# A change to a kernel

A Trainium2 kernel in Tile for eight cores. Each change is traced through the code before it is run; then its result is given, and at the end why.

## The inputs

From the reference program:

~~~python
kernel_name = 'mk_flamingo_gated_d1_seqx_r2_4d1db9'
~~~

The reference program's inputs, by name, type and shape, before any split over the cores:

~~~text
x: bfloat16 [8, 512, 512]
ctx_1024: bfloat16 [8, 512, 512]
g_xattn: bfloat16 [1]
g_ffn: bfloat16 [1]
L0_xattn_Wq: bfloat16 [512, 512]
L0_xattn_bq: bfloat16 [512]
L0_xattn_Wk: bfloat16 [512, 512]
L0_xattn_bk: bfloat16 [512]
L0_xattn_Wv: bfloat16 [512, 512]
L0_xattn_bv: bfloat16 [512]
L0_xattn_Wo: bfloat16 [512, 512]
L0_xattn_bo: bfloat16 [512]
L0_ffn_Wr: bfloat16 [512, 8]
L0_ffn_br: bfloat16 [8]
L0_ffn_W1: bfloat16 [8, 512, 2048]
L0_ffn_b1: bfloat16 [8, 2048]
L0_ffn_W2: bfloat16 [8, 2048, 512]
L0_ffn_b2: bfloat16 [8, 512]
~~~

## The kernel

This version passes the check below.

~~~python
import math
import numpy as np
import concourse.bass as bass
from concourse import mybir
from concourse.masks import make_identity
F32 = mybir.dt.float32
BF = mybir.dt.bfloat16
U32 = mybir.dt.uint32
I32 = mybir.dt.int32
ACT = mybir.ActivationFunctionType
ALU = mybir.AluOpType
AX = mybir.AxisListType
GROUPS = [list(range(8))]
CAP = 615
SLOTS = 640
NKEY = 32
ROUNDS = 5
BIG = 1.0e6
SAFE = 60.0 * 60.0 * 32.0
def input_shard_spec():
    s = ("core_a", "core_b", "hbm")
    return {
        "x": (s, None, None),
        "ctx_1024": (s, None, None),
        "L0_ffn_W1": (s, None, None),
        "L0_ffn_b1": (s, None),
        "L0_ffn_W2": (s, None, None),
        "L0_ffn_b2": (s, None),
    }
def _const_table():
    cols = {}
    parts = []
    at = 0
    def add(name, a):
        nonlocal at
        a = np.asarray(a, np.float32)
        if a.ndim == 1:
            a = np.broadcast_to(a[None, :], (128, a.shape[0]))
        parts.append(a)
        cols[name] = (at, at + a.shape[1])
        at += a.shape[1]
    p = np.arange(128)
    add("iota", np.arange(SLOTS))
    add("tri", (p[:, None] < p[None, :]))
    b, t = np.meshgrid(np.arange(8), np.arange(4), indexing="ij")
    add("frow", (t * 1024 + b * 128).reshape(-1))
    add("pcol", p[:, None])
    add("kp1", np.arange(1, NKEY + 1))
    add("slot1", (np.arange(5)[None, :] * 128 + p[:, None] + 1))
    add("eoff", np.arange(8) * SLOTS)
    add("iota8", np.arange(8))
    add("blk", (p[:, None] // 32 == np.arange(32)[None, :]))
    return np.ascontiguousarray(np.concatenate(parts, 1)), cols
def kernel(tc, ins, outs):
    nc = tc.nc
    V, S, G, T = nc.vector, nc.scalar, nc.gpsimd, nc.tensor
    out = outs[0]
    ctab, ccol = _const_table()
    ctab_d = nc.inline_tensor(ctab, name="ctab")
    import contextlib
    with contextlib.ExitStack() as es:
        sb = es.enter_context(tc.sbuf_pool(name="sb", bufs=1))
        wk = es.enter_context(tc.sbuf_pool(name="wk", bufs=3))
        dr = es.enter_context(tc.tile_pool(name="dr", bufs=1, space=bass.MemoryType.DRAM))
        pa_cm = tc.sbuf_pool(name="pa", bufs=1)
        pa = pa_cm.__enter__()
        pa_cm2 = tc.sbuf_pool(name="wkP", bufs=12)
        wkP = pa_cm2.__enter__()
        psS = es.enter_context(tc.psum_pool(name="psS", bufs=2))
        psO = es.enter_context(tc.psum_pool(name="psO", bufs=1))
        psN = es.enter_context(tc.psum_pool(name="psN", bufs=1))
        psG = es.enter_context(tc.psum_pool(name="psG", bufs=2))
        es.enter_context(tc.manual_schedule())
        x_sb = pa.tile([128, 4, 512], BF, name="x_sb")
        xv = ins["x"][0].rearrange("(t p) d -> p t d", p=128)
        wT = {nm: pa.tile([128, 4, 512], BF, name="T_" + nm) for nm in ("Wk", "ctx", "Wq", "Wv", "Wo")}
        src = {"Wk": ins["L0_xattn_Wk"][:, :], "ctx": ins["ctx_1024"][0], "Wq": ins["L0_xattn_Wq"][:, :],
               "Wv": ins["L0_xattn_Wv"][:, :], "Wo": ins["L0_xattn_Wo"][:, :]}
        def load_T(nm, lo=0, hi=512):
            nc.sync.dma_start_transpose(out=wT[nm][:, :, lo:hi], in_=src[nm][lo:hi, :])
        brow = sb.tile([24, 128], BF, name="brow")
        g2 = sb.tile([128, 2], BF, name="g2")
        bv_b = pa.tile([128, 512], BF, name="bv_b")
        bo_b = pa.tile([128, 512], BF, name="bo_b")
        br_b = sb.tile([128, 8], BF, name="br_b")
        wr = sb.tile([128, 4, 8], BF, name="wr")
        b2r = sb.tile([1, 512], BF, name="b2r")
        ct = sb.tile([128, ctab.shape[1]], F32, name="ct")
        w1 = sb.tile([128, 4, 2048], BF, name="w1")
        w2 = sb.tile([128, 16, 512], BF, name="w2")
        for tt in range(4):
            nc.sync.dma_start(out=x_sb[:, tt], in_=xv[:, tt])
        nc.scalar.dma_start(out=brow[0:4, :], in_=ins["L0_xattn_bq"][:].rearrange("(c p) -> c p", p=128))
        nc.scalar.dma_start(out=brow[4:8, :], in_=ins["L0_xattn_bk"][:].rearrange("(c p) -> c p", p=128))
        nc.scalar.dma_start(out=brow[8:24, :], in_=ins["L0_ffn_b1"][0].rearrange("(c p) -> c p", p=128))
        nc.scalar.dma_start(out=g2[:, 0:1], in_=ins["g_xattn"][:].unsqueeze(0).to_broadcast([128, 1]))
        nc.scalar.dma_start(out=g2[:, 1:2], in_=ins["g_ffn"][:].unsqueeze(0).to_broadcast([128, 1]))
        load_T("Wk", 0, 128)
        load_T("ctx")
        load_T("Wq", 0, 128)
        load_T("Wv")
        load_T("Wk", 128, 512)
        load_T("Wq", 128, 512)
        nc.sync.dma_start(out=bv_b[:], in_=ins["L0_xattn_bv"][:].unsqueeze(0).to_broadcast([128, 512]))
        load_T("Wo")
        nc.sync.dma_start(out=bo_b[:], in_=ins["L0_xattn_bo"][:].unsqueeze(0).to_broadcast([128, 512]))
        nc.sync.dma_start(out=ct[:], in_=ctab_d[:, :])
        nc.sync.dma_start(out=br_b[:], in_=ins["L0_ffn_br"][:].unsqueeze(0).to_broadcast([128, 8]))
        nc.sync.dma_start(out=wr[:], in_=ins["L0_ffn_Wr"][:].rearrange("(c p) e -> p c e", p=128))
        nc.sync.dma_start(out=b2r[:], in_=ins["L0_ffn_b2"][:, :])
        nc.sync.dma_start(out=w1[:], in_=ins["L0_ffn_W1"][0].rearrange("(c p) h -> p c h", p=128))
        nc.sync.dma_start(out=w2[:], in_=ins["L0_ffn_W2"][0].rearrange("(c p) d -> p c d", p=128))
        def C(name):
            a, b = ccol[name]
            return ct[:, a:b]
        ones_bf = sb.tile([128, 128], BF, name="ones_bf")
        V.memset(ones_bf[:], 1.0)
        warm = pa.tile([128, 512], BF, name="warm")
        V.memset(warm[:], 0.0)
        nhalf = sb.tile([128, 8], F32, name="nhalf")
        G.memset(nhalf[:], -0.5)
        ident = sb.tile([128, 128], BF, name="ident")
        make_identity(nc, ident[:])
        identf = pa.tile([128, 128], F32, name="identf")
        G.tensor_copy(identf[:], ident[:])
        ej = pa.tile([128, 4, 32], BF, name="ej")
        G.memset(ej[:], 0.0)
        for j in range(4):
            G.memset(ej[:, j, j:j + 1], 1.0)
        tg = sb.tile([128, 2], F32, name="tg")
        S.activation(tg[:], g2[:], ACT.Tanh)
        pw = psO.tile([128, 512], F32, name="po")
        def spin(n):
            for i in range(n):
                T.matmul(pw[:], lhsT=ones_bf[:], rhs=warm[:], start=True, stop=True)
        spin(11)
        bias = sb.tile([128, 24], F32, name="bias")
        pb = psG.tile([128, 4, 128], BF, name="pg")
        T.transpose(pb[:, 0, 0:24], brow[:], ident[0:24, 0:24])
        V.tensor_copy(bias[:], pb[:, 0, 0:24])
        def transpose4(src_, dst, cp):
            pt = psG.tile([128, 4, 128], BF, name="pg")
            for dc in range(4):
                T.transpose(pt[:, dc, :], src_[:, dc * 128:(dc + 1) * 128], ident[:])
            cp(dst, pt[:])
        def ln_stats(src_):
            st = wk.tile([128, 6], F32, name="st")
            mv = wk.tile([128, 4], F32, name="mv")
            V.bn_stats(st[:], src_)
            V.bn_aggr(mv[:, 0:2], st[:])
            V.tensor_scalar(out=mv[:, 2:3], in0=mv[:, 1:2], scalar1=1e-5, scalar2=None, op0=ALU.add)
            G.tensor_tensor(out=mv[:, 3:4], in0=mv[:, 2:3], in1=nhalf[:, 0:1], op=ALU.pow)
            return mv
        def ln_apply(src_, dst, mv):
            V.tensor_scalar(out=dst, in0=src_, scalar1=mv[:, 0:1], scalar2=mv[:, 3:4], op0=ALU.subtract, op1=ALU.mult)
        xn = pa.tile([128, 4, 512], BF, name="xn")
        xnT = pa.tile([128, 4, 512], BF, name="xnT")
        QT = pa.tile([128, 4, 512], BF, name="QT")
        KT = pa.tile([128, 4, 512], BF, name="KT")
        Vt = pa.tile([128, 4, 512], BF, name="Vt")
        sqK = pa.tile([128, 4, 512], BF, name="sqK")
        sqQ = pa.tile([128, 4, 512], BF, name="sqQ")
        xb = pa.tile([128, 4, 512], F32, name="xb")
        tbo = pa.tile([128, 512], F32, name="tbo")
        OT = pa.tile([128, 4, 512], BF, name="OT")
        x2 = sb.tile([128, 4, 512], F32, name="x2")
        xn2 = sb.tile([128, 4, 512], BF, name="xn2")
        logits = sb.tile([128, 4, 8], F32, name="logits")
        gsend = sb.tile([128, 8, 4], F32, name="gsend")
        oh1 = sb.tile([128, 4, 8], F32, name="oh1")
        oh2 = sb.tile([128, 4, 8], F32, name="oh2")
        ppool = pa
        scale = 1.0 / math.sqrt(32.0)
        def proj_T(dst, w, rhs, j, bcol, eng, lo=0, hi=512):
            pq = psG.tile([128, 512], F32, name="pg")
            for dc in range(4):
                T.matmul(pq[:, 0:hi - lo], lhsT=w[:, dc, j * 128:(j + 1) * 128], rhs=rhs[:, dc, lo:hi], start=(dc == 0), stop=(dc == 3))
            if eng == "act":
                S.activation(dst[:, j, lo:hi], pq[:, 0:hi - lo], ACT.Identity, bias=bias[:, bcol:bcol + 1], scale=1.0)
            else:
                V.tensor_scalar(out=dst[:, j, lo:hi], in0=pq[:, 0:hi - lo], scalar1=bias[:, bcol:bcol + 1], scalar2=None, op0=ALU.add)
        def K(j, eng="dve"):
            proj_T(KT, wT["Wk"], wT["ctx"], j, 4 + j, eng)
            G.tensor_tensor(out=sqK[:, j], in0=KT[:, j], in1=KT[:, j], op=ALU.mult)
        def Q(j, qc, eng="dve"):
            proj_T(QT, wT["Wq"], xnT, j, j, eng, qc * 256, qc * 256 + 256)
            if qc == 1:
                G.tensor_tensor(out=sqQ[:, j], in0=QT[:, j], in1=QT[:, j], op=ALU.mult)
        def proj_V(kt):
            pv_ = psG.tile([128, 512], F32, name="pg")
            for dc in range(4):
                T.matmul(pv_[:], lhsT=wT["ctx"][:, dc, kt * 128:(kt + 1) * 128], rhs=wT["Wv"][:, dc, :], start=(dc == 0), stop=(dc == 3))
            V.tensor_tensor(out=Vt[:, kt, :], in0=pv_[:], in1=bv_b[:], op=ALU.add)
        units = [(qc, j, kh, pr) for qc in range(2) for j in range(4) for kh in range(2) for pr in range(2)]
        def scores(u):
            qc, j, kh, pr = u
            ps = psS.tile([128, 2, 512], F32, name="ps")
            for kl in range(2):
                kt = kh * 2 + kl
                for i in range(2):
                    r = 32 * (2 * pr + i)
                    T.matmul(ps[:, i, kl * 256:(kl + 1) * 256], lhsT=KT[r:r + 32, j, kt * 128:(kt + 1) * 128],
                             rhs=QT[r:r + 32, j, qc * 256:(qc + 1) * 256], start=True, stop=True, tile_position=(r, 0))
            return ps
        def expo(ps):
            P = wkP.tile([128, 2, 512], BF, name="P")
            S.activation(P[:], ps[:], ACT.Exp, scale=scale)
            return P
        os_t = {}
        Ou = pa.tile([128, 4, 512], F32, name="Ou")
        Ssb = pa.tile([128, 256], F32, name="Ssb")
        Rq = pa.tile([128, 2, 4, 4], F32, name="Rq")
        Rw = pa.tile([128, 2, 4, 4, 32], F32, name="Rw")
        def pv(qc, j, kh, Ps):
            if kh == 0 and j % 2 == 0:
                os_t[0] = psO.tile([128, 2, 256], F32, name="po")
            if kh == 0 and j == 0 and qc == 0:
                os_t[1] = psN.tile([128, 2, 256], F32, name="pn")
            os_, sm_ = os_t[0], os_t[1]
            for kl in range(2):
                kt = kh * 2 + kl
                first = kt == 0
                last = kt == 3
                for h in range(4):
                    T.matmul(os_[32 * h:32 * h + 32, j % 2, :], lhsT=Vt[:, kt, (4 * j + h) * 32:(4 * j + h + 1) * 32],
                             rhs=Ps[h // 2][:, h % 2, kl * 256:(kl + 1) * 256],
                             start=(first and j % 2 == 0), stop=last, tile_position=(0, 32 * h), skip_group_check=True)
                for h in range(4):
                    T.matmul(sm_[32 * h:32 * h + 32, qc, :], lhsT=ej[:, j, :],
                             rhs=Ps[h // 2][:, h % 2, kl * 256:(kl + 1) * 256],
                             start=(first and j == 0 and qc == 0), stop=(last and j == 3), tile_position=(0, 32 * h), skip_group_check=True)
            if kh == 1:
                V.tensor_copy(Ou[:, j, qc * 256:qc * 256 + 256], os_[:, j % 2, :])
            if kh == 1 and j == 3:
                V.tensor_copy(Ssb[:], sm_[:, qc, :])
        def norm_T(qc, big):
            pt = psG.tile([128, 2, 128], F32, name="pg")
            for t in range(2):
                T.transpose(pt[:, t, :], Ssb[:, t * 128:(t + 1) * 128], identf[:])
            V.reciprocal(Rq[:].rearrange("p t j h -> p t h j"), pt[:].rearrange("p t (h c) -> p t h c", c=32)[:, :, :, 0:4])
            big(Rw[:, 0], Rq[:, 0].unsqueeze(3).to_broadcast([128, 4, 4, 32]))
            big(Rw[:, 1], Rq[:, 1].unsqueeze(3).to_broadcast([128, 4, 4, 32]))
        def norm_R(qc, j0):
            pr_ = psG.tile([128, 2, 256], F32, name="pg")
            for jj in range(2):
                for t in range(2):
                    T.matmul(pr_[:, jj, t * 128:(t + 1) * 128], lhsT=Rw[:, t, j0 + jj].rearrange("p h c -> p (h c)"), rhs=identf[:],
                             start=True, stop=True)
            V.tensor_tensor(out=OT[:, j0:j0 + 2, qc * 256:(qc + 1) * 256], in0=pr_[:], in1=Ou[:, j0:j0 + 2, qc * 256:(qc + 1) * 256], op=ALU.mult)
        tails = {}
        def tail_A(tt):
            py = psG.tile([128, 512], F32, name="pg")
            for j in range(4):
                T.matmul(py[:], lhsT=OT[:, j, tt * 128:(tt + 1) * 128], rhs=wT["Wo"][:, j, :], start=(j == 0), stop=(j == 3))
            V.scalar_tensor_tensor(out=x2[:, tt], in0=py[:], scalar=tg[:, 0:1], in1=xb[:, tt], op0=ALU.mult, op1=ALU.add)
            tails[tt] = ln_stats(x2[:, tt])
        def tail_N(tt):
            ln_apply(x2[:, tt], xn2[:, tt], tails[tt])
        def tail_B(tt, cp):
            xT = wk.tile([128, 4, 128], BF, name="xT")
            transpose4(xn2[:, tt], xT[:], cp)
            tails[tt] = xT
        def tail_C(tt):
            xT = tails[tt]
            pl = psG.tile([128, 8], F32, name="pg")
            for dc in range(4):
                T.matmul(pl[:], lhsT=xT[:, dc, :], rhs=wr[:, dc, :], start=(dc == 0), stop=(dc == 3))
            V.tensor_tensor(out=logits[:, tt, :], in0=pl[:], in1=br_b[:], op=ALU.add)
        def gate(t0, t1):
            n = t1 - t0
            srt = wk.tile([128, 4, 8], F32, name="srt")
            ids = wk.tile([128, 4, 8], U32, name="ids")
            idf = wk.tile([128, 4, 8], F32, name="idf")
            ex = wk.tile([128, 4, 8], F32, name="ex")
            sm = wk.tile([128, 4], F32, name="sm")
            for tt in range(t0, t1):
                V.max(out=srt[:, tt, :], in_=logits[:, tt, :])
            V.tensor_tensor(out=ex[:, t0:t1], in0=logits[:, t0:t1], in1=srt[:, t0:t1, 0:1].to_broadcast([128, n, 8]), op=ALU.subtract)
            S.activation(ex[:, t0:t1], ex[:, t0:t1], ACT.Exp)
            for tt in range(t0, t1):
                V.max_index(out=ids[:, tt, :], in_max=srt[:, tt, :], in_values=logits[:, tt, :])
            V.tensor_copy(idf[:, t0:t1], ids[:, t0:t1])
            i8 = C("iota8").unsqueeze(1).to_broadcast([128, n, 8])
            V.tensor_tensor(out=oh1[:, t0:t1], in0=i8, in1=idf[:, t0:t1, 0:1].to_broadcast([128, n, 8]), op=ALU.is_equal)
            V.tensor_tensor(out=oh2[:, t0:t1], in0=i8, in1=idf[:, t0:t1, 1:2].to_broadcast([128, n, 8]), op=ALU.is_equal)
            V.reduce_sum(out=sm[:, t0:t1], in_=ex[:, t0:t1], axis=AX.X)
            V.reciprocal(sm[:, t0:t1], sm[:, t0:t1])
            msk = wk.tile([128, 4, 8], F32, name="msk")
            V.tensor_tensor(out=msk[:, t0:t1], in0=oh1[:, t0:t1], in1=oh2[:, t0:t1], op=ALU.add)
            V.tensor_tensor(out=ex[:, t0:t1], in0=ex[:, t0:t1], in1=sm[:, t0:t1].unsqueeze(2).to_broadcast([128, n, 8]), op=ALU.mult)
            V.tensor_tensor(out=gsend[:].rearrange("p e t -> p t e")[:, t0:t1], in0=ex[:, t0:t1], in1=msk[:, t0:t1], op=ALU.mult)
        qk = sb.tile([128, 4], F32, name="qk")
        flag = sb.tile([1, 1], I32, name="flag")
        blk = pa.tile([128, 32], BF, name="blk")
        okh = pa.tile([128, 1], BF, name="okh")
        def bound(sq, col):
            pg_ = psG.tile([128, 512], F32, name="pg")
            for j in range(4):
                T.matmul(pg_[32 * j:32 * j + 32, :], lhsT=blk[:], rhs=sq[:, j, :], start=True, stop=True, tile_position=(0, 32 * j), skip_group_check=True)
            V.reduce_max(out=qk[:, col:col + 1], in_=pg_[:], axis=AX.X)
        def bound_flag():
            V.tensor_tensor(out=qk[:, 2:3], in0=qk[:, 0:1], in1=qk[:, 1:2], op=ALU.mult)
            V.tensor_scalar(out=okh[:], in0=qk[:, 2:3], scalar1=SAFE, scalar2=None, op0=ALU.is_le)
            pf = psG.tile([128, 8], F32, name="pg")
            T.matmul(pf[0:1, 0:1], lhsT=okh[:], rhs=ones_bf[:, 0:1], start=True, stop=True)
            V.tensor_copy(flag[:], pf[0:1, 0:1])
        def ln1(tt):
            mv = ln_stats(x_sb[:, tt])
            return mv
        def ln1_apply(tt, mv, cp):
            ln_apply(x_sb[:, tt], xn[:, tt], mv)
            transpose4(xn[:, tt], xnT[:, :, tt * 128:(tt + 1) * 128], cp)
        mvs = {}
        for tt in range(2):
            mvs[tt] = ln1(tt)
        for tt in range(2):
            ln_apply(x_sb[:, tt], xn[:, tt], mvs[tt])
        for tt in range(2, 4):
            mvs[tt] = ln1(tt)
        spin(4)
        transpose4(xn[:, 0], xnT[:, :, 0:128], S.copy)
        spin(2)
        transpose4(xn[:, 1], xnT[:, :, 128:256], S.copy)
        for tt in range(2, 4):
            ln_apply(x_sb[:, tt], xn[:, tt], mvs[tt])
        spin(2)
        K(0, "act")
        Q(0, 0, "dve")
        wsink = pa.tile([128, 8], F32, name="wsink")
        V.tensor_copy(wsink[:], pw[:, 0:8])
        def base():
            G.tensor_copy(blk[:], C("blk"))
            G.tensor_scalar(out=tbo[:], in0=bo_b[:], scalar1=tg[:, 0:1], scalar2=None, op0=ALU.mult)
            for tt in range(4):
                G.tensor_tensor(out=xb[:, tt], in0=tbo[:], in1=x_sb[:, tt], op=ALU.add)
        def xT(tt):
            transpose4(xn[:, tt], xnT[:, :, tt * 128:(tt + 1) * 128], V.tensor_copy)
        bg = {
            0: [lambda: K(1)],
            1: [lambda: Q(1, 0)],
            2: [lambda: proj_V(0)],
            3: [lambda: proj_V(1)],
            4: [lambda: K(2)],
            5: [lambda: Q(2, 0), lambda: proj_V(2), lambda: base()],
            6: [lambda: proj_V(3)],
            7: [lambda: K(3)],
            8: [lambda: Q(3, 0)],
            9: [lambda: xT(2)],
            10: [lambda: xT(3)],
            11: [lambda: Q(0, 1)],
            12: [lambda: Q(1, 1)],
            13: [lambda: Q(2, 1)],
            14: [lambda: Q(3, 1)],
            15: [lambda: bound(sqK, 0)],
            17: [lambda: norm_T(0, G.tensor_copy)],
            19: [lambda: norm_R(0, 0)],
            20: [lambda: norm_R(0, 2)],
            21: [lambda: tail_A(0)],
            22: [lambda: tail_N(0), lambda: tail_A(1)],
            23: [lambda: tail_N(1), lambda: bound(sqQ, 1)],
            24: [lambda: tail_B(0, V.tensor_copy)],
            25: [lambda: tail_B(1, V.tensor_copy)],
            26: [lambda: tail_C(0), bound_flag],
            27: [lambda: tail_C(1)],
            28: [lambda: gate(0, 2)],
        }
        pvs = {5: [0], 7: [1], 8: [2], 9: [3], 10: [4], 12: [5]}
        for m in range(6, 16):
            pvs.setdefault(2 * m + 2, []).append(m)
        Ps = {}
        cur = scores(units[0])
        for n in range(32):
            nxt = scores(units[n + 1]) if n + 1 < 32 else None
            Ps[n] = expo(cur)
            cur = nxt
            for m in pvs.get(n, []):
                qc, j, kh, pr = units[2 * m]
                pv(qc, j, kh, (Ps[2 * m], Ps[2 * m + 1]))
            for f in bg.get(n, []):
                f()
        pv(1, 3, 1, (Ps[30], Ps[31]))
        norm_T(1, S.copy)
        norm_R(1, 0)
        norm_R(1, 2)
        def exact_attention():
            with tc.For_i(0, 4, 1) as qt, tc.For_i(0, 4, 1) as j:
                qs = wk.tile([128, 1, 128], BF, name="qs_")
                ks = wk.tile([128, 1, 512], BF, name="ks_")
                vs = wk.tile([128, 4, 128], BF, name="vs_")
                ot = wk.tile([128, 1, 128], BF, name="ot_")
                V.tensor_copy(qs[:], QT[:, bass.ds(j, 1), bass.ds(qt * 128, 128)])
                V.tensor_copy(ks[:], KT[:, bass.ds(j, 1), :])
                V.tensor_copy(vs[:], Vt[:, :, bass.ds(j * 128, 128)])
                for i in range(4):
                    r = 32 * i
                    ps = psS.tile([128, 2, 512], F32, name="ps")
                    T.matmul(ps[:, 0, :], lhsT=qs[r:r + 32, 0, :], rhs=ks[r:r + 32, 0, :], start=True, stop=True, tile_position=(r, 0))
                    mx = wk.tile([128, 4], F32, name="mx")
                    V.reduce_max(out=mx[:, 0:1], in_=ps[:, 0, :], axis=AX.X)
                    V.tensor_scalar(out=mx[:, 1:2], in0=mx[:, 0:1], scalar1=-scale, scalar2=None, op0=ALU.mult)
                    Pf = wk.tile([128, 512], F32, name="Pf")
                    S.activation(Pf[:], ps[:, 0, :], ACT.Exp, bias=mx[:, 1:2], scale=scale, accum_out=mx[:, 2:3])
                    V.reciprocal(mx[:, 3:4], mx[:, 2:3])
                    Pn = wk.tile([128, 512], BF, name="Pn")
                    V.tensor_scalar(out=Pn[:], in0=Pf[:], scalar1=mx[:, 3:4], scalar2=None, op0=ALU.mult)
                    PT = wk.tile([128, 4, 128], BF, name="PT")
                    transpose4(Pn[:], PT[:], V.tensor_copy)
                    po = psO.tile([128, 2, 256], F32, name="po")
                    for kt in range(4):
                        T.matmul(po[r:r + 32, 0, 0:128], lhsT=vs[:, kt, r:r + 32], rhs=PT[:, kt, :],
                                 start=(kt == 0), stop=(kt == 3), tile_position=(0, r), skip_group_check=True)
                    V.tensor_copy(ot[r:r + 32, 0, :], po[r:r + 32, 0, 0:128])
                V.tensor_copy(OT[:, bass.ds(j, 1), bass.ds(qt * 128, 128)], ot[:])
            for tt in range(2):
                tail_A(tt)
                tail_N(tt)
                tail_B(tt, V.tensor_copy)
                tail_C(tt)
            gate(0, 2)
        safe = nc.values_load(flag[0:1, 0:1], min_val=0, max_val=128)
        with tc.If(safe < 128):
            exact_attention()
        tail_A(2)
        tail_N(2)
        tail_A(3)
        tail_B(2, S.copy)
        tail_N(3)
        tail_C(2)
        tail_B(3, S.copy)
        tail_C(3)
        gate(2, 4)
        pa_cm2.__exit__(None, None, None)
        pa_cm.__exit__(None, None, None)
        pb_ = es.enter_context(tc.sbuf_pool(name="pb", bufs=1, reuse_waits="tile"))
        xall = dr.tile([4, 8, 128, 512], BF, name="xall")
        R = sb.tile([128, 8, 4], F32, name="R")
        with tc.collective(replica_groups=GROUPS, shared_outs=[xall[:], R[:]], sems=5) as cc:
            cc.remote_dma_broadcast_einops(R[:], gsend[:], remote_sem=cc.sems[4], rearrange="R p S f -> S p R f")
            for tt in range(4):
                cc.remote_dma_broadcast_einops(xall[tt], xn2[:, tt, :], remote_sem=cc.sems[tt], repeat="R p f -> S R p f")
            cc.wait_inc(cc.sems[4], 16, acquire=[R[:]])
            for tt in range(4):
                cc.wait_inc(cc.sems[tt], 16, acquire=[xall[tt]])
        Rf = R[:].rearrange("p b t -> p (b t)")
        lo = sb.tile([128, 1], F32, name="lo")
        V.memset(lo[:], 0.0)
        for r in range(ROUNDS):
            w = float(NKEY) ** -(r + 1)
            thr = wk.tile([128, NKEY], F32, name="thr")
            V.tensor_scalar(out=thr[:], in0=C("kp1"), scalar1=w, scalar2=lo[:], op0=ALU.mult, op1=ALU.add)
            cmp = wk.tile([128, 32, NKEY], BF, name="cmp")
            V.tensor_tensor(out=cmp[:], in0=Rf.unsqueeze(2).to_broadcast([128, 32, NKEY]),
                            in1=thr[:].unsqueeze(1).to_broadcast([128, 32, NKEY]), op=ALU.is_ge)
            pc = psG.tile([128, 4, NKEY], F32, name="pg")
            for f in range(8):
                T.matmul(pc[:].rearrange("p a k -> p (a k)"), lhsT=ones_bf[:], rhs=cmp[:, f * 4:(f + 1) * 4, :].rearrange("p a k -> p (a k)"),
                         start=(f == 0), stop=(f == 7))
            cnt = wk.tile([128, NKEY], F32, name="cnt")
            V.reduce_sum(out=cnt[:], in_=pc[:].rearrange("p a k -> p k a"), axis=AX.X)
            sel = wk.tile([128, NKEY], F32, name="sel")
            nsel = wk.tile([128, 1], F32, name="nsel")
            V.tensor_scalar(out=sel[:], in0=cnt[:], scalar1=float(CAP) - 0.5, scalar2=None, op0=ALU.is_ge, op1=ALU.add, accum_out=nsel[:])
            V.tensor_scalar(out=lo[:], in0=nsel[:], scalar1=w, scalar2=lo[:], op0=ALU.mult, op1=ALU.add)
        thr_f = sb.tile([128, 1], F32, name="thr_f")
        V.tensor_scalar(out=thr_f[:], in0=lo[:], scalar1=1e-30, scalar2=None, op0=ALU.max)
        mask = sb.tile([128, 32], F32, name="mask")
        V.tensor_scalar(out=mask[:], in0=Rf, scalar1=thr_f[:], scalar2=None, op0=ALU.is_ge)
        zero32 = sb.tile([128, 32], F32, name="zero32")
        G.memset(zero32[:], 0.0)
        cs = sb.tile([128, 32], F32, name="cs")
        V.tensor_tensor_scan(out=cs[:], data0=mask[:], data1=zero32[:], initial=0.0, op0=ALU.add, op1=ALU.add)
        pbase = psG.tile([128, 8], F32, name="pg")
        T.matmul(pbase[:, 0:1], lhsT=C("tri"), rhs=cs[:, 31:32], start=True, stop=True)
        be = sb.tile([128, 2], F32, name="be")
        V.tensor_copy(be[:, 0:1], pbase[:, 0:1])
        V.tensor_tensor(out=be[:, 1:2], in0=be[:, 0:1], in1=cs[:, 31:32], op=ALU.add)
        oh_a = sb.tile([128, SLOTS], BF, name="oh_a")
        V.tensor_scalar(out=oh_a[:], in0=C("iota"), scalar1=be[:, 0:1], scalar2=None, op0=ALU.is_ge)
        OH = sb.tile([128, SLOTS], BF, name="OH")
        V.scalar_tensor_tensor(out=OH[:], in0=C("iota"), scalar=be[:, 1:2], in1=oh_a[:], op0=ALU.is_lt, op1=ALU.mult)
        tab = sb.tile([128, 100], BF, name="tab")
        V.tensor_tensor(out=tab[:, 0:32], in0=cs[:], in1=mask[:], op=ALU.mult)
        bi = sb.tile([128, 2], I32, name="bi")
        V.tensor_copy(bi[:, 0:1], be[:, 0:1])
        V.tensor_scalar(out=bi[:, 1:2], in0=bi[:, 0:1], scalar1=63, scalar2=None, op0=ALU.bitwise_and)
        V.tensor_copy(tab[:, 33:34], bi[:, 1:2])
        V.tensor_tensor(out=tab[:, 32:33], in0=be[:, 0:1], in1=bi[:, 1:2], op=ALU.subtract)
        V.tensor_copy(tab[:, 34:35], C("pcol"))
        V.tensor_copy(tab[:, 35:67], Rf)
        V.tensor_tensor(out=tab[:, 67:99], in0=Rf, in1=tab[:, 35:67], op=ALU.subtract)
        pt = psS.tile([128, 5, 100], F32, name="ps")
        for c in range(5):
            T.matmul(pt[:, c, 0:99], lhsT=OH[:, c * 128:(c + 1) * 128], rhs=tab[:, 0:99], start=True, stop=True)
        tg_sb = sb.tile([128, 5, 100], F32, name="tg_sb")
        V.tensor_copy(tg_sb[:, :, 0:99], pt[:, :, 0:99])
        rel = sb.tile([128, 5], F32, name="rel")
        V.tensor_tensor(out=rel[:], in0=C("slot1"), in1=tg_sb[:, :, 32], op=ALU.subtract)
        V.tensor_tensor(out=rel[:], in0=rel[:], in1=tg_sb[:, :, 33], op=ALU.subtract)
        eq = sb.tile([128, 5, 32], F32, name="eq")
        V.tensor_tensor(out=eq[:], in0=tg_sb[:, :, 0:32], in1=rel[:].unsqueeze(2).to_broadcast([128, 5, 32]), op=ALU.is_equal)
        er = sb.tile([128, 5, 32], F32, name="er")
        V.tensor_tensor(out=er[:], in0=eq[:], in1=C("frow").unsqueeze(1).to_broadcast([128, 5, 32]), op=ALU.mult)
        rowf = sb.tile([128, 5], F32, name="rowf")
        V.reduce_sum(out=rowf[:], in_=er[:], axis=AX.X)
        rowi = sb.tile([128, 5], I32, name="rowi")
        V.tensor_tensor(out=rowi[:], in0=rowf[:], in1=tg_sb[:, :, 34], op=ALU.add)
        xg = pb_.tile([128, 5, 512], BF, name="xg")
        xrows = xall[:].rearrange("t b p d -> (t b p) d")
        for c in range(5):
            G.indirect_dma_start(out=xg[:, c, :], out_offset=None, in_=xrows,
                                 in_offset=bass.IndirectOffsetOnAxis(ap=rowi[:, c:c + 1].bitcast(U32), axis=0))
        gt = sb.tile([128, 5, 32], F32, name="gt")
        V.tensor_tensor(out=gt[:], in0=tg_sb[:, :, 35:67], in1=tg_sb[:, :, 67:99], op=ALU.add)
        V.tensor_tensor(out=gt[:], in0=gt[:], in1=eq[:], op=ALU.mult)
        gs = sb.tile([128, 5], F32, name="gs")
        V.reduce_sum(out=gs[:], in_=gt[:], axis=AX.X)
        V.tensor_scalar(out=gs[:], in0=gs[:], scalar1=tg[:, 1:2], scalar2=None, op0=ALU.mult)
        slot = sb.tile([128, 32], F32, name="slot")
        V.tensor_scalar(out=slot[:], in0=cs[:], scalar1=be[:, 0:1], scalar2=-1.0, op0=ALU.add, op1=ALU.add)
        ok = sb.tile([128, 32], F32, name="ok")
        V.tensor_scalar(out=ok[:], in0=slot[:], scalar1=float(CAP) - 0.5, scalar2=None, op0=ALU.is_lt)
        V.tensor_tensor(out=ok[:], in0=ok[:], in1=mask[:], op=ALU.mult)
        V.tensor_scalar(out=slot[:], in0=slot[:], scalar1=-BIG, scalar2=None, op0=ALU.add)
        ssend = sb.tile([128, 8, 4], F32, name="ssend")
        ssf = ssend[:].rearrange("p b t -> p (b t)")
        V.tensor_tensor(out=ssf, in0=slot[:], in1=ok[:], op=ALU.mult)
        V.tensor_scalar(out=ssf, in0=ssf, scalar1=BIG, scalar2=None, op0=ALU.add)
        Q = sb.tile([128, 8, 4], F32, name="Q")
        with tc.collective(replica_groups=GROUPS, shared_outs=[Q[:]], sems=1) as cc:
            cc.remote_dma_broadcast_einops(Q[:], ssend[:], remote_sem=cc.sems[0], rearrange="R p S f -> S p R f")
            cc.wait_inc(cc.sems[0], 16, acquire=[Q[:]])
        xgT = pb_.tile([128, 4, SLOTS], BF, name="xgT")
        for c in range(5):
            transpose4(xg[:, c, :], xgT[:, :, c * 128:(c + 1) * 128], V.tensor_copy if c % 2 else S.copy)
        hT = pb_.tile([128, 16, SLOTS], BF, name="hT")
        for hh in range(16):
            ph = psS.tile([128, 2, 512], F32, name="ps")
            for dc in range(4):
                for n in range(2):
                    T.matmul(ph[:, n, 0:320], lhsT=w1[:, dc, hh * 128:(hh + 1) * 128], rhs=xgT[:, dc, n * 320:(n + 1) * 320],
                             start=(dc == 0), stop=(dc == 3))
            S.activation(hT[:, hh, :].rearrange("p (a b) -> p a b", a=2), ph[:, :, 0:320], ACT.Silu, bias=bias[:, 8 + hh:9 + hh], scale=1.0)
        ybuf = dr.tile([8, SLOTS, 512], BF, name="ybuf")
        qo = sb.tile([128, 8, 4], F32, name="qo")
        V.tensor_tensor(out=qo[:], in0=Q[:], in1=C("eoff").unsqueeze(2).to_broadcast([128, 8, 4]), op=ALU.add)
        yi = sb.tile([128, 2, 4], I32, name="yi")
        for k, oh in enumerate((oh1, oh2)):
            qm = wk.tile([128, 4, 8], F32, name="qm")
            V.tensor_tensor(out=qm[:], in0=qo[:].rearrange("p e t -> p t e"), in1=oh[:], op=ALU.mult)
            qs = wk.tile([128, 4], F32, name="qs")
            V.reduce_sum(out=qs[:], in_=qm[:], axis=AX.X)
            V.tensor_copy(yi[:, k, :], qs[:])
        yg = pb_.tile([128, 2, 4, 512], BF, name="yg")
        G.memset(yg[:], 0.0)
        with tc.collective(replica_groups=GROUPS, shared_outs=[ybuf[:]], sems=5) as cc:
            for c in range(5):
                py = psO.tile([128, 512], F32, name="po")
                T.matmul(py[:], lhsT=ones_bf[0:1, :], rhs=b2r[:], start=True, stop=False)
                for hh in range(16):
                    T.matmul(py[:], lhsT=hT[:, hh, c * 128:(c + 1) * 128], rhs=w2[:, hh, :], start=False, stop=(hh == 15))
                yo = wk.tile([128, 512], BF, name="yo")
                S.activation(yo[:], py[:], ACT.Copy, scale=gs[:, c:c + 1])
                cc.remote_dma_broadcast_einops(ybuf[:, c * 128:(c + 1) * 128, :], yo[:], remote_sem=cc.sems[c], repeat="R p f -> S R p f")
            for c in range(5):
                cc.wait_inc(cc.sems[c], 16, acquire=[ybuf[:, c * 128:(c + 1) * 128, :]])
        yrows = ybuf[:].rearrange("e s d -> (e s) d")
        fin = pb_.tile([128, 4, 512], BF, name="fin")
        fall = pb_.tile([128, 4, 8, 512], BF, name="fall")
        with tc.collective(replica_groups=GROUPS, shared_outs=[fall[:]], sems=4) as cc:
            for tt in range(4):
                for k in range(2):
                    G.indirect_dma_start(out=yg[:, k, tt, :], out_offset=None, in_=yrows,
                                         in_offset=bass.IndirectOffsetOnAxis(ap=yi[:, k, tt:tt + 1].bitcast(U32), axis=0),
                                         oob_is_err=False)
                t1 = wk.tile([128, 512], F32, name="t1")
                V.tensor_tensor(out=t1[:], in0=x2[:, tt], in1=yg[:, 0, tt, :], op=ALU.add)
                V.tensor_tensor(out=fin[:, tt], in0=t1[:], in1=yg[:, 1, tt, :], op=ALU.add)
                cc.remote_dma_broadcast_einops(fall[:, tt], fin[:, tt], remote_sem=cc.sems[tt], repeat="R p f -> S p R f")
            for tt in range(4):
                cc.wait_inc(cc.sems[tt], 16, acquire=[fall[:, tt]])
        ov = out.rearrange("b (t p) d -> p t b d", p=128)
        for tt in range(4):
            eng = nc.sync if tt % 2 == 0 else nc.scalar
            eng.dma_start(out=ov[:, tt], in_=fall[:, tt])
~~~

## The check

Each version is built for the chip and then run in the instruction-level simulator with its race detector on. The run must end, and the outputs must be finite and agree with the reference within bounds. A version can fail by a data race, a semaphore race, a deadlock, NaN or inf, wrong values, a read of memory that it has not written, or a refusal by the build. The simulator fills memory that was never written with NaN and refuses most reads of bytes that still belong to an earlier tile. Tile gives a tile its slot at its first write; tiles of one tag take their slots in the order in which the code first writes them, while other ready work may be reordered; a deadlock over slots is found when the kernel is built.

## Change 1, to the kernel above

~~~diff
--- before.py
+++ after.py
@@ -67,8 +67,7 @@
         pa_cm2 = tc.sbuf_pool(name="wkP", bufs=12)
         wkP = pa_cm2.__enter__()
         psS = es.enter_context(tc.psum_pool(name="psS", bufs=2))
-        psO = es.enter_context(tc.psum_pool(name="psO", bufs=1))
-        psN = es.enter_context(tc.psum_pool(name="psN", bufs=1))
+        psO = es.enter_context(tc.psum_pool(name="psO", bufs=2))
         psG = es.enter_context(tc.psum_pool(name="psG", bufs=2))
         es.enter_context(tc.manual_schedule())
         x_sb = pa.tile([128, 4, 512], BF, name="x_sb")
@@ -95,8 +94,8 @@
         nc.scalar.dma_start(out=brow[8:24, :], in_=ins["L0_ffn_b1"][0].rearrange("(c p) -> c p", p=128))
         nc.scalar.dma_start(out=g2[:, 0:1], in_=ins["g_xattn"][:].unsqueeze(0).to_broadcast([128, 1]))
         nc.scalar.dma_start(out=g2[:, 1:2], in_=ins["g_ffn"][:].unsqueeze(0).to_broadcast([128, 1]))
+        load_T("ctx")
         load_T("Wk", 0, 128)
-        load_T("ctx")
         load_T("Wq", 0, 128)
         load_T("Wv")
         load_T("Wk", 128, 512)
@@ -133,11 +132,11 @@
         def spin(n):
             for i in range(n):
                 T.matmul(pw[:], lhsT=ones_bf[:], rhs=warm[:], start=True, stop=True)
-        spin(11)
+        spin(10)
         bias = sb.tile([128, 24], F32, name="bias")
         pb = psG.tile([128, 4, 128], BF, name="pg")
         T.transpose(pb[:, 0, 0:24], brow[:], ident[0:24, 0:24])
-        V.tensor_copy(bias[:], pb[:, 0, 0:24])
+        S.copy(bias[:], pb[:, 0, 0:24])
         def transpose4(src_, dst, cp):
             pt = psG.tile([128, 4, 128], BF, name="pg")
             for dc in range(4):
@@ -207,32 +206,39 @@
             S.activation(P[:], ps[:], ACT.Exp, scale=scale)
             return P
         os_t = {}
-        Ou = pa.tile([128, 4, 512], F32, name="Ou")
+        Ou = pa.tile([128, 4, 256], F32, name="Ou")
         Ssb = pa.tile([128, 256], F32, name="Ssb")
         Rq = pa.tile([128, 2, 4, 4], F32, name="Rq")
         Rw = pa.tile([128, 2, 4, 4, 32], F32, name="Rw")
         def pv(qc, j, kh, Ps):
-            if kh == 0 and j % 2 == 0:
+            if kh == 0 and j == 0 and qc == 0:
+                os_t[1] = psO.tile([128, 2, 256], F32, name="po")
+            if kh == 0 and (j % 2 == 0 or qc == 1):
                 os_t[0] = psO.tile([128, 2, 256], F32, name="po")
-            if kh == 0 and j == 0 and qc == 0:
-                os_t[1] = psN.tile([128, 2, 256], F32, name="pn")
-            os_, sm_ = os_t[0], os_t[1]
+            os_ = os_t[0]
+            sm_ = os_t[1][:, 0, :] if qc == 0 else os_[:, 1, :]
+            o_ = os_[:, j % 2, :] if qc == 0 else os_[:, 0, :]
             for kl in range(2):
                 kt = kh * 2 + kl
                 first = kt == 0
                 last = kt == 3
                 for h in range(4):
-                    T.matmul(os_[32 * h:32 * h + 32, j % 2, :], lhsT=Vt[:, kt, (4 * j + h) * 32:(4 * j + h + 1) * 32],
+                    T.matmul(o_[32 * h:32 * h + 32, :], lhsT=Vt[:, kt, (4 * j + h) * 32:(4 * j + h + 1) * 32],
                              rhs=Ps[h // 2][:, h % 2, kl * 256:(kl + 1) * 256],
-                             start=(first and j % 2 == 0), stop=last, tile_position=(0, 32 * h), skip_group_check=True)
+                             start=(first and (j % 2 == 0 or qc == 1)), stop=last, tile_position=(0, 32 * h), skip_group_check=True)
                 for h in range(4):
-                    T.matmul(sm_[32 * h:32 * h + 32, qc, :], lhsT=ej[:, j, :],
+                    T.matmul(sm_[32 * h:32 * h + 32, :], lhsT=(ej[:, j, :] if qc == 0 else ones_bf[:, 0:32]),
                              rhs=Ps[h // 2][:, h % 2, kl * 256:(kl + 1) * 256],
-                             start=(first and j == 0 and qc == 0), stop=(last and j == 3), tile_position=(0, 32 * h), skip_group_check=True)
-            if kh == 1:
-                V.tensor_copy(Ou[:, j, qc * 256:qc * 256 + 256], os_[:, j % 2, :])
-            if kh == 1 and j == 3:
-                V.tensor_copy(Ssb[:], sm_[:, qc, :])
+                             start=(first and j == 0 and qc == 0), stop=(last and (j == 3 or qc == 1)), tile_position=(0, 32 * h), skip_group_check=True)
+            if kh == 1 and qc == 0:
+                V.tensor_copy(Ou[:, j, :], o_)
+                if j == 3:
+                    V.tensor_copy(Ssb[:], sm_)
+            if kh == 1 and qc == 1:
+                rc = wk.tile([128, 256], F32, name="rc")
+                for c0, c1 in (((0, 256),) if j < 3 else ((0, 128), (128, 256))):
+                    V.reciprocal(rc[:, c0:c1], sm_[:, c0:c1])
+                    V.tensor_tensor(out=OT[:, j, 256 + c0:256 + c1], in0=o_[:, c0:c1], in1=rc[:, c0:c1], op=ALU.mult)
         def norm_T(qc, big):
             pt = psG.tile([128, 2, 128], F32, name="pg")
             for t in range(2):
@@ -246,7 +252,7 @@
                 for t in range(2):
                     T.matmul(pr_[:, jj, t * 128:(t + 1) * 128], lhsT=Rw[:, t, j0 + jj].rearrange("p h c -> p (h c)"), rhs=identf[:],
                              start=True, stop=True)
-            V.tensor_tensor(out=OT[:, j0:j0 + 2, qc * 256:(qc + 1) * 256], in0=pr_[:], in1=Ou[:, j0:j0 + 2, qc * 256:(qc + 1) * 256], op=ALU.mult)
+            V.tensor_tensor(out=OT[:, j0:j0 + 2, qc * 256:(qc + 1) * 256], in0=pr_[:], in1=Ou[:, j0:j0 + 2, :], op=ALU.mult)
         tails = {}
         def tail_A(tt):
             py = psG.tile([128, 512], F32, name="pg")
@@ -315,19 +321,15 @@
             mvs[tt] = ln1(tt)
         for tt in range(2):
             ln_apply(x_sb[:, tt], xn[:, tt], mvs[tt])
+        K(0, "act")
+        spin(1)
+        transpose4(xn[:, 0], xnT[:, :, 0:128], S.copy)
+        transpose4(xn[:, 1], xnT[:, :, 128:256], V.tensor_copy)
+        spin(1)
+        Q(0, 0, "dve")
+        wsink = pa.tile([128, 8], F32, name="wsink")
         for tt in range(2, 4):
             mvs[tt] = ln1(tt)
-        spin(4)
-        transpose4(xn[:, 0], xnT[:, :, 0:128], S.copy)
-        spin(2)
-        transpose4(xn[:, 1], xnT[:, :, 128:256], S.copy)
-        for tt in range(2, 4):
-            ln_apply(x_sb[:, tt], xn[:, tt], mvs[tt])
-        spin(2)
-        K(0, "act")
-        Q(0, 0, "dve")
-        wsink = pa.tile([128, 8], F32, name="wsink")
-        V.tensor_copy(wsink[:], pw[:, 0:8])
         def base():
             G.tensor_copy(blk[:], C("blk"))
             G.tensor_scalar(out=tbo[:], in0=bo_b[:], scalar1=tg[:, 0:1], scalar2=None, op0=ALU.mult)
@@ -336,15 +338,14 @@
         def xT(tt):
             transpose4(xn[:, tt], xnT[:, :, tt * 128:(tt + 1) * 128], V.tensor_copy)
         bg = {
-            0: [lambda: K(1)],
-            1: [lambda: Q(1, 0)],
-            2: [lambda: proj_V(0)],
-            3: [lambda: proj_V(1)],
+            0: [lambda: proj_V(0), lambda: V.tensor_copy(wsink[:], pw[:, 0:8])],
+            1: [lambda: K(1)],
+            2: [lambda: Q(1, 0), lambda: proj_V(1)],
+            3: [lambda: proj_V(2)],
             4: [lambda: K(2)],
-            5: [lambda: Q(2, 0), lambda: proj_V(2), lambda: base()],
-            6: [lambda: proj_V(3)],
+            5: [lambda: Q(2, 0), lambda: proj_V(3), lambda: base()],
             7: [lambda: K(3)],
-            8: [lambda: Q(3, 0)],
+            8: [lambda: Q(3, 0), lambda: [ln_apply(x_sb[:, t], xn[:, t], mvs[t]) for t in (2, 3)]],
             9: [lambda: xT(2)],
             10: [lambda: xT(3)],
             11: [lambda: Q(0, 1)],
@@ -355,16 +356,16 @@
             17: [lambda: norm_T(0, G.tensor_copy)],
             19: [lambda: norm_R(0, 0)],
             20: [lambda: norm_R(0, 2)],
-            21: [lambda: tail_A(0)],
-            22: [lambda: tail_N(0), lambda: tail_A(1)],
-            23: [lambda: tail_N(1), lambda: bound(sqQ, 1)],
-            24: [lambda: tail_B(0, V.tensor_copy)],
-            25: [lambda: tail_B(1, V.tensor_copy)],
-            26: [lambda: tail_C(0), bound_flag],
-            27: [lambda: tail_C(1)],
-            28: [lambda: gate(0, 2)],
+            22: [lambda: tail_A(0)],
+            23: [lambda: tail_N(0), lambda: tail_A(1)],
+            24: [lambda: bound(sqQ, 1)],
+            25: [lambda: tail_N(1), lambda: tail_B(0, V.tensor_copy)],
+            26: [bound_flag],
+            27: [lambda: tail_B(1, V.tensor_copy)],
+            28: [lambda: tail_C(0)],
+            29: [lambda: tail_C(1)],
         }
-        pvs = {5: [0], 7: [1], 8: [2], 9: [3], 10: [4], 12: [5]}
+        pvs = {4: [0], 6: [1], 8: [2], 9: [3], 10: [4], 12: [5]}
         for m in range(6, 16):
             pvs.setdefault(2 * m + 2, []).append(m)
         Ps = {}
@@ -379,9 +380,6 @@
             for f in bg.get(n, []):
                 f()
         pv(1, 3, 1, (Ps[30], Ps[31]))
-        norm_T(1, S.copy)
-        norm_R(1, 0)
-        norm_R(1, 2)
         def exact_attention():
             with tc.For_i(0, 4, 1) as qt, tc.For_i(0, 4, 1) as j:
                 qs = wk.tile([128, 1, 128], BF, name="qs_")
@@ -423,6 +421,7 @@
         tail_A(2)
         tail_N(2)
         tail_A(3)
+        gate(0, 2)
         tail_B(2, S.copy)
         tail_N(3)
         tail_C(2)
~~~

### Trace

**Step 1. The hunks in order.**
- Pools: `psN` is removed and `psO` goes to `bufs=2`, so tag "po" has two banks.
- The "ctx" transposed load moves ahead of "Wk" 0:128, both on the sync queue.
- `spin(10)` replaces `spin(11)`. `bias` is evacuated by `S.copy`.
- `Ou` shrinks to [128, 4, 256]. `pv` is rewritten: for qc=0, outputs and sums lie in two "po" tiles; for qc=1, each j has one tile with outputs in half 0 and sums in half 1. A new tile `rc` appears in `wk`.
- `norm_R` reads `Ou[:, j0:j0 + 2, :]`.
- The prologue moves `K(0, "act")` first, puts `ln1` of tiles 2 and 3 after `Q(0, 0)`, and defers their `ln_apply` to `bg[8]` and the `wsink` copy to `bg[0]`.
- The `bg` and `pvs` tables shift. The qc=1 `norm_T`/`norm_R` go. `gate(0, 2)` moves after `tail_A(3)`.

**Step 2. PSUM space.** `psS` holds 2 tiles of [128, 2, 512] F32, 4 KiB each, which is 4 banks. `psO` has 2 and `psG` has 2. The sum is 8 banks of 2 KiB, exactly the PSUM.

**Step 3. Can the two "po" slots deadlock?** The first writes come in this order: `pw` in `spin(10)`, then, in `pv(0,0,0)`, `os_t[0]` (its matmuls precede the `sm_` ones), then `os_t[1]`. `pw` takes slot 0 and the first output tile takes slot 1. The sums tile needs slot 0, so `pw` must be finished. Its last reader is `V.tensor_copy(wsink[:], pw[:, 0:8])` in `bg[0]`, while the first `pv` runs at n=4, and no `spin` follows.
At m=4 (n=10, j=2) a new output tile needs slot 1, freed by the `Ou` copy of j=1 at m=3 (n=9). The sums tile holds slot 0 until `V.tensor_copy(Ssb[:], sm_)` at m=7 (n=16). At m=8 (n=18) the qc=1 j=0 tile needs a slot, and both earlier tiles have been read out. Tile j=1 takes the other slot, and j=2 waits for the `tensor_tensor` of j=0 at m=9. Every wait points back in program order, and taking slots in `tile()` order instead also works. The cycle does not exist.

**Step 4. Do the written-bits give right sums for qc=1?** The sums have `start=(first and j == 0 and qc == 0)`, so never a start for qc=1. For kt=0, four output matmuls with `start=(first and (j % 2 == 0 or qc == 1))` true come first, one per quadrant h. By the Trainium skill's PSUM page, a start clears the bits of the whole 2 KiB bank in the quadrants written. Then the four sum matmuls find columns 256..511 clear and overwrite. The output writes set only columns 0..255. For kt=1, 2, 3 both halves accumulate. No later start touches that bank, because kh=1 has kt=2 and 3 and `first` is false. The sums are complete after kt=3.

**Step 5. qc=0 accumulation.** The sums tile gets its start at j=0, kt=0, and accumulates over all j with `ej[:, j, :]`, which puts head h of j in row 32h+j. Odd j writes half 1 of the output tile, whose bits the even j's start left clear, and overwrites. `sm_` columns 256..511 of that tile are never read. `Ssb` then holds rows 32h+0..3, which `norm_T` picks with `[:, :, :, 0:4]`.

**Step 6. qc=1 values.** `ones_bf[:, 0:32]` is [128, 32], so all 32 rows of head h receive the head's sum. The output rows 32h..32h+31 are the head's 32 dimensions, so `rc` lines up element for element. `V.reciprocal` has one PSUM input, and the `tensor_tensor` has `o_` in PSUM and `rc` in SBUF, within the rule of one PSUM tensor input. Columns are 256+c0..256+c1: for j<3 256..512; for j=3, 256..384 and 384..512. All of OT's second half is written, so dropping `norm_T(1)` and `norm_R(1)` leaves no gap. The engine reads and TensorE's next writes lie in different banks, and the same bank is reused only after the tile's release.

**Step 7. `Ou` and space.** `Ou[:, j, :]` takes 256 columns, `o_` is [128, 256], and `pr_` is [128, 2, 256]: shapes match. Only qc=0 calls remain. `pa` loses 4 KiB and `wk` gains 3 × 1 KiB. After `pa` closes, the peak is about 74 KiB in `pb`, against about 79 KiB plus 24 KiB of `wkP` before; the larger phase shrank.

**Step 8. Are scores fed in time?** `scores(n+1)` is issued at iteration n. j=1 is units[4], issued at n=3; `K(1)` is at 1 and `Q(1, 0)` at 2. units[8] is issued at n=7; K(2) at 4, Q(2,0) at 5. units[12] at n=11; 7 and 8. units[16] at n=15; Q(0,1) at 11. units[28] at n=27; Q(3,1) at 14. Each writer precedes its reader.

**Step 9. Is V written before `pv`?** m=0 at n=4 needs kt 0 and 1: `proj_V(0)` at 0, `proj_V(1)` at 2. m=1 at n=6 needs kt 2 and 3: 3 and 5. P tiles for m=0 are 0 and 1, for m=1 are 2 and 3, for m=14 (n=30) 28 and 29; m=15 runs after the loop. At most a few of 12 slots are held.

**Step 10. Layer-norm tiles.** `mv` has 3 slots and four tiles. The fourth takes the first's slot, whose last use, `ln_apply` of tile 0, comes before `ln1(2)`. Tiles 2 and 3 are held to `bg[8]`, and the next `ln_stats` is at n=22. `xT(2)` at 9 and `xT(3)` at 10 follow `ln_apply`, and `Q(0, 1)` at 11 reads columns 256..511. Q(j,0) reads only 0..255, written in the prologue.

**Step 11. Prologue.** `K(0)` reads `bias[:, 4:5]`, which `S.copy` has written from `pb`; a narrow PSUM read by ScalarE is legal. `psG` tiles are each read before the next but one is written.

**Step 12. Tail chain and gate.** OT's first half is ready at n=20, `tail_A(0)` is at 22, `tail_N(0)` at 23, `tail_B(0)` at 25, `tail_C(0)` at 28; for tile 1, 23, 25, 27 and 29. `tails[tt]` still holds `mv` at each `tail_N` and `xT` at each `tail_C`. `bound(sqQ, 1)` at 24 precedes `bound_flag` at 26, and `blk` comes from `base` at 5. `gate(0, 2)` after the If reads logits from `tail_C` or from the exact path; running it twice rewrites the same values. `gsend` and `oh1`/`oh2` are complete before the collective.

**Step 13. Weighing.** No fault was found. The riskiest new access is the startless sum in half 1 of the output bank for qc=1; the preceding start on `o_` in each quadrant closes it. Second is the shared "po" tag, closed by the `wsink` copy in `bg[0]`. The forecast is a pass.

Verdict before the run: it passes the check (chance of passing: 88 in 100).

### Result

The version passed the check.

## Why change 1 passed

A near version read memory that it had not written, or went out of bounds:

~~~text
concourse.bass_interp.WorkerFailure: Worker process crashed during simulation: 1 (exit code 1), 2 (exit code 1), 3 (exit code 1), 4 (exit code 1), 5 (exit code 1), 6 (exit code 1), 7 (exit code 1), 8 (exit code 1)
Worker 1 raised RuntimeError: Attempt to read data for sbuf tensor Vt_199 (id: 34) accessed memory that's uninitialized
(The other workers' errors are in this exception's `raised`, and on stderr.)
~~~

From that version to this one:

~~~diff
--- before.py
+++ after.py
@@ -344,6 +344,5 @@
             3: [lambda: proj_V(2)],
             4: [lambda: K(2)],
-            5: [lambda: Q(2, 0), lambda: base()],
-            6: [lambda: proj_V(3)],
+            5: [lambda: Q(2, 0), lambda: proj_V(3), lambda: base()],
             7: [lambda: K(3)],
             8: [lambda: Q(3, 0), lambda: [ln_apply(x_sb[:, t], xn[:, t], mvs[t]) for t in (2, 3)]],
~~~

The place where the near version differs is the first `pv` of the second key half. `pvs` holds `6: [1]`, and `units[2]` is (qc 0, j 0, kh 1, pr 0), so `pv(0, 0, 1, ...)` runs at n=6 and reads `Vt[:, kt, ...]` for kt 2 and 3. Inside one trip the code runs `for m in pvs.get(n, [])` before `for f in bg.get(n, [])`, so a producer in `bg[6]` is traced after that reader.

Here `proj_V(2)` is in `bg[3]` and `proj_V(3)` in `bg[5]`, and both are traced before n=6. Tile then makes the matmuls wait for `V.tensor_tensor(out=Vt[:, kt, :], ...)`.

The near version had `6: [lambda: proj_V(3)]`. There the reader preceded the only writer of `Vt[:, 3]`, so no write stood before it to wait for. The message says `sbuf tensor Vt_199` was read uninitialized. It does not print the slice; the code leaves only kt 3, since that call is all that moved and the other three slices are written by `bg[3]`. The rule comes from the message and the loop's order in the code.

The shared bank for qc=1 holds through the start on `o_`, which by the Trainium skill's PSUM page clears the bank's bits in the quadrant before the sum matmul overwrites its half.

The trace in hindsight. The forecast was right. Step 9 decided it: "m=1 at n=6 needs kt 2 and 3: 3 and 5", which matches `bg[3]`, `bg[5]` and `6: [1]`. It did not write down that `pvs` runs before `bg` in a trip, though with 5 before 6 the conclusion does not need it. Step 13 ranked the startless sum and the "po" tag above this place, while the near version broke here.

The recount gives 8 PSUM banks, 75776 bytes in `pb` (74 KiB), and about 79 KiB in `pa` after the change. The pass settles, in the simulator, the doubts about slots, written-bits and the moved tails. No run on a chip is shown.

To carry over. When a change moves producers and consumers between trips of a hand-made schedule, check for each slice that its write is traced before its first read, including which table runs first within the same trip.
